# A change to a kernel

A Trainium2 kernel in raw Bass. Each change is traced through the code before it is run; then its result is given, and at the end why.

## The inputs

From the reference program:

~~~python
kernel_name = 'mk_conv_seq_d2_conv_nchw1024_d26d3c'
~~~

The reference program's inputs, by name, type and shape:

~~~text
x: float32 [2, 1024, 64, 64]
L0_conv_w1: float32 [256, 1024, 1, 1]
L0_conv_g1: float32 [256]
L0_conv_b1: float32 [256]
L0_conv_m1: float32 [256]
L0_conv_v1: float32 [256]
L0_conv_w_off: float32 [18, 256, 3, 3]
L0_conv_b_off: float32 [18]
L0_conv_w2: float32 [256, 256, 3, 3]
L0_conv_g2: float32 [256]
L0_conv_b2: float32 [256]
L0_conv_m2: float32 [256]
L0_conv_v2: float32 [256]
L0_conv_w3: float32 [1024, 256, 1, 1]
L0_conv_g3: float32 [1024]
L0_conv_b3: float32 [1024]
L0_conv_m3: float32 [1024]
L0_conv_v3: float32 [1024]
L1_conv_Wt: float32 [512, 1024]
L1_conv_Wp: float32 [512, 1024]
L1_conv_Wg: float32 [512, 1024]
L1_conv_Wz: float32 [1024, 512]
L1_conv_gn_w: float32 [1024]
L1_conv_gn_b: float32 [1024]
~~~

## The kernel

This version passes the check below. Parts that the changes do not touch are left out, as marked.

~~~python
import concourse.bass as bass
from concourse import mybir
import math
fp32 = mybir.dt.float32
f32r = mybir.dt.float32r
i32 = mybir.dt.int32
ALU = mybir.AluOpType
ACT = mybir.ActivationFunctionType
AX = mybir.AxisListType
IMGS, CIN, CMID, SIDE, CP = 2, 1024, 256, 64, 512
PIX = SIDE * SIDE
NPX = 512
CHUNKS = PIX // NPX
ALLC = IMGS * CHUNKS
ROWS = NPX // SIDE
TILES = NPX // 128
KIN, KMID, KCP = CIN // 128, CMID // 128, CP // 128
# ... lines 18 to 44 left out
GROUPS = 3 * KCP
XR = 3
ZRING = 71
NOUT = 8
ZT = KIN * CHUNKS
INBANK = IMGS * ZT - 6
# ... lines 51 to 72 left out
def corner(u, c):
    return 2 + (c if gathers(u) == 1 else (0, 2, 1, 3)[c])
def f_points():
    ends, n = [], 0
    for s in range(ALLC + 2):
        for point in range(7):
            if s == 9 and point > 3 or 10 <= s < ALLC and point > 1 or s == ALLC and point == 3:
                n += 1
            ends.append(n)
    return ends
def p_points(start):
    ends, n = [], start
    for c in range(ALLC):
        first = n
        for q in range(GROUPS):
            n = min(UNITS, first + (2 * TAPS if c else 2 * TAPS - 1) * (q + 1) // GROUPS)
            ends.append(n)
    return ends
# ... lines 91 to 98 stand in the diff
    return (r // 2 if r % 2 else 5 + r // 2) * SIDE
def o1_rows(o, k):
    at = k * O1_ROWS * SIDE
    return o[:, at:at + 12 * SIDE].rearrange("p (b c) -> p b c", b=2)[:, :, 0:4 * SIDE].rearrange("p b (m x) -> p b m x", x=SIDE)
def by_kind(o1f, k):
    return o1f[:, k, :].rearrange("p (m b x) -> p b m x", b=2, x=SIDE)
def o1_row(o, r):
    return o[:, 0:KMID * O1_ROWS * SIDE].rearrange("p (k c) -> p k c", k=KMID)[:, :, row_at(r):row_at(r) + SIDE]
def at_least(eng, sem, value):
    if value > 0:
        eng.wait_ge(sem, value)
def product(nc, out, wh, wl, xh, xl, first, last):
    nc.tensor.matmul(out, wh, xh, start=first, stop=False)
    nc.tensor.matmul(out, wh, xl, start=False, stop=False)
    return nc.tensor.matmul(out, wl, xh, start=False, stop=last)
class Memory:
    def __init__(self, nc):
        self.nc = nc
# ... lines 117 to 131 left out
def program(nc, d):
    m = Memory(nc)
    KB = 1024
    G_AT = m.region(24 * KB)
    G = [[m.put(f"g{i}_{j}", [128, 4, CMID], at=G_AT + 4 * KB * (2 * j + i)) for j in range(GD)] for i in range(2)]
    A_AT = m.region(8 * KB)
# ... lines 138 to 149 left out
    FA, FB = [m.put(f"fa{i}", [128, KIN]) for i in range(IMGS)], [m.put(f"fb{i}", [128, KIN]) for i in range(IMGS)]
    FIN = [m.put(f"fin{i}", [128, 6]) for i in range(IMGS)]
# ... lines 152 to 195 left out
    XB = [m.put(f"xb{i}", [128, 2, NPX], at=G_AT + 16 * KB + 4 * KB * i) for i in range(2)]
    XS = [m.put(f"xs{i}", [128, NPX], at=G_AT + 16 * KB + 2 * KB * i) for i in range(4)]
    TB = m.put("tb", [128, KCP, NPX], at=A_AT)
# ... lines 199 to 202 left out
    Z = [m.put(f"z{i}", [128, NPX], at=at) for i, at in enumerate(z_at)]
# ... lines 204 to 212 left out
    XT = XB + [m.put(f"xt{i}", [128, 2, NPX], at=at) for i, at in enumerate(early + [at + 4 * KB * i for i in range(4) for at in (R1, G_AT)] + late)]
# ... lines 214 to 217 left out
    RING = [BANK[i] for i in (2, 3, 4, 7)]
    YP, OP = BANK[5], BANK[6]
    def conv1_banks(s):
        return (YP, OP) if s == 1 else ACC
    ZB = [BANK[i] for i in (2, 3, 4, 7, 5, 6)]
    PT, PM = BANK[0], BANK[1]
    def o2_tiles(n):
        return (O2H, O2L) if n else (O2H0, O2L0)
    def pair_sums(p):
        return ACL0[:, 2 * p:2 * p + 2, :] if p < 2 else (AO, ACL)[p % 2]
    def transpose_bank(n, k):
        return BANK[5 + k] if n else BANK[k]
    def expansion_bank(n, o):
        return BANK[(0, 1, 5, 6)[o % 4]]
    used = []
    def sem(name):
        used.append(nc.alloc_semaphore(name))
        return used[-1]
# ... lines 236 to 247 stand in the diff
    yp_done, y_done, ys_done, op_done, off_done = (sem(n) for n in ("yp_done", "y_done", "ys_done", "op_done", "off_done"))
    sum3_done = sem("sum3_done")
    tab_chain, tab_done, tab_out, tab_last = sem("tab_chain"), sem("tab_done"), sem("tab_out"), sem("tab_last")
    tbl_in, g_in, g_used = sems("tbl_in", 3), [sems(f"g{i}_in", GD + 1) for i in range(2)], sems("g_used", 2)
    prod_done, a_done, half_done, fold_done = sem("prod_done"), sems("a_done", 2), sem("half_done"), sem("fold_done")
    st_in, wh_done, wl_done = sems("st_in", 3), sem("wh_done"), sem("wl_done")
    tr_done, o2_done, o2h_done, o2l_done = sem("tr_done"), sem("o2_done"), sem("o2h_done"), sem("o2l_done")
    xf_in, w3_done, xr_done, x1_done, x1_out = sems("xf_in", 2), sem("w3_done"), sem("xr_done"), sem("x1_done"), sems("x1_out", 2)
    x1h_done, x1l_done, k_done, mm_done = sem("x1h_done"), sem("x1l_done"), sem("k_done"), sem("mm_done")
    gs_done, pg_done, ppg_done, ts_done, t_out = sem("gs_done"), sem("pg_done"), sem("ppg_done"), sem("ts_done"), sem("t_out")
    sums_set, tot_done, totp_done, coef_done = sem("sums_set"), sem("tot_done"), sem("totp_done"), sem("coef_done")
    t_in, u_done, u2_done, yh_done, yl_done = sem("t_in"), sem("u_done"), sem("u2_done"), sem("yh_done"), sem("yl_done")
    z_done, z_ev, y_used, stat_done, ag_done = sem("z_done"), sem("z_ev"), sem("y_used"), sem("stat_done"), sem("ag_done")
    dev_done = sem("dev_done")
    shift_chain, moved_done = sem("shift_chain"), sem("moved_done")
    mu_done, var_done, fin_chain, fstd_done, fin_ready = sem("mu_done"), sem("var_done"), sem("fin_chain"), sem("fstd_done"), sem("fin_ready")
    xs_in, xb_in, sum_done, o_done, out_done = sems("xs_in", len(XS)), sems("xb_in", len(XB) + len(early)), sem("sum_done"), sem("o_done"), sems("out_done", NOUT)
    xw_in, xy_in = sem("xw_in"), sem("xy_in")
# ... lines 266 to 290 left out
    def x1_slot(j):
        return (j - ZT // 2) % len(XT)
    def x1_before(j):
        return max((i + 1 for i in range(ZT // 2, j) if x1_slot(i) == x1_slot(j)), default=ZT // 2)
    def x1_landed(j):
        slot, over_w = x1_slot(j), len(XT) - len(late)
        if slot < len(xb_in):
            return xb_in[slot], 16 * sum(1 for i in range(ZT // 2, j + 1) if x1_slot(i) == slot)
        return (xw_in, 16 * (over_w - len(xb_in))) if slot < over_w else (xy_in, 16 * len(late))
    def out_tile(i):
        return Z[i % ZRING][:] if i < INBANK else XT[x1_slot(i // 2)][:, i % 2, :]
# ... lines 302 to 312 left out
    with nc.Block() as block:
        @block.sync
        def _(sp):
            def load_x(i):
                s, q = divmod(i, 4)
                if i == 0:
                    sp.dma_start(XIN[0][:, 0, :], x_v[0][:, 0, 0:NPX]).then_inc(x0_in, 16)
                    sp.dma_start(XIN[0][:, 1, :], x_v[0][:, 1, 0:NPX]).then_inc(x_in[0], 16)
                    return
                at_least(sp, xl_done, i - XR + 1)
                sp.dma_start(XIN[i % XR][:], x_v[s // CHUNKS][:, 2 * q:2 * q + 2, s % CHUNKS * NPX:(s % CHUNKS + 1) * NPX]).then_inc(x_in[i % XR], 16)
            def store_v(s, t):
                quad = 2 * s + t // 2
                img, y = quad // QUADS, 4 * (quad % QUADS)
                for j in PARTS[t % 2]:
# ... lines 328 to 330 left out
                    sp.wait_ge(v_ev, 10 * quad + 2 * j + 2)
                    def rows(table, at, taps):
                        return table[at:at + taps * GRID].rearrange("(t r) c -> r t c", r=GRID)[y // 2 * SIDE:y // 2 * SIDE + 128]
                    if wide:
                        table, at = d["vwide"][img], HEAD + 2 * j * GRID
                        sp.dma_start(rows(table, at + wide_even(WIDE[img]), wide), vb[:, 0:wide].rearrange("p t a c -> p t (a c)")).then_inc(done, 16)
                        sp.dma_start(rows(table, at + SIDE, wide)[:, :, 0:CMID], vb[:, 0:wide, 1, :]).then_inc(done, 16)
                        sp.dma_start(rows(table, at, wide)[:, :, CMID:2 * CMID], vb[:, 0:wide, 0, :]).then_inc(done, 16)
                    if one:
                        at = HEAD + (2 * j + wide - WIDE[img]) * GRID
                        for a in range(2):
                            sp.dma_start(rows(d["vone"][img], at + a * one_odd(WIDE[img]), one), vb[:, wide:wide + one, a, :]).then_inc(done, 16)
            def stage(w):
                if stage_user(w) is not None:
                    sp.wait_ge(wl_done, stage_user(w) + 1)
                if w < 2:
                    src = d["w3"][:, w * CIN:(w + 1) * CIN]
                elif w < 2 + GROUPS:
                    src = d["wl1"][:, (w - 2) * 1024:(w - 1) * 1024]
                else:
                    src = d["wz"][:, (w - 2 - GROUPS) * 1024:(w - 1 - GROUPS) * 1024]
                sp.dma_start(STAGE[stage_slot(w)][:], src).then_inc(st_in[stage_slot(w)], 16)
            for q in range(4):
                cols = slice(512 * q, 512 * q + 512)
                sp.dma_start(W1R[:, cols], d["w1"][:, cols]).then_inc(w1_in[q], 16)
                if q < XR:
                    load_x(q)
            for dst, src in ((BN1, "bn1"), (BN2, "bn2"), (BN3, "bn3")):
                sp.dma_start(dst[:], d[src]).then_inc(bn_in, 16)
            for i in range(XR, 2 * XR):
                load_x(i)
            for j, (lo, hi) in enumerate(VGROUPS):
                if j in (2, 3):
                    load_x(2 * XR + j - 2)
                sp.dma_start(W2R[:, :, lo:hi], d["w2"][:, :, lo:hi]).then_inc(w2_in[j], 16)
# ... lines 366 to 374 stand in the diff
                sp.dma_start(d["tbl"][img][:, HALF * h:HALF * h + HALF], TAB[:]).then_inc(tab_out, 16)
            def load_xf(n, h):
                if n == 0:
                    sp.wait_ge(x_used, 4 * ALLC)
                else:
                    sp.wait_ge(x1l_done, KIN * (n - 1) + 4 * h + 4)
                    sp.wait_ge(x1_out[h], 16 * n)
                src = x_v[n // CHUNKS][:, 4 * h:4 * h + 4, n % CHUNKS * NPX:(n % CHUNKS + 1) * NPX]
                sp.dma_start(XF[:, 4 * h:4 * h + 4, :], src).then_inc(xf_in[h], 16)
            for s in range(ALLC + 1):
                if s == 0:
                    for i in range(2 * XR + 2, 2 * XR + 4):
                        load_x(i)
                if s == ALLC - 1:
                    for w in range(2):
                        stage(w)
                if s == ALLC:
                    for h in range(2):
# ... lines 393 to 400 left out
                if w in (7, 8):
                    load_xf(1, w - 7)
            for c in range(ALLC):
                n = c + 1
                if n < ALLC:
                    if c:
                        for h in range(2):
                            load_xf(n, h)
                else:
                    sp.wait_ge(g_used[1], UNITS)
                    for w in range(2 + GROUPS, 6 + GROUPS):
                        stage(w)
            def load_xs(i):
                at_least(sp, sum_done, i - len(XS) + 1)
                sp.dma_start(XS[i % len(XS)][:], d["x1"][i // KIN][:, i % KIN, :]).then_inc(xs_in[i % len(XS)], 16)
            def load_x1(j):
                slot = x1_slot(j)
                sp.wait_ge(sum_done, 2 * x1_before(j))
# ... lines 419 to 425 stand in the diff
                for i in range(n - NOUT, n):
                    sp.wait_ge(out_done[i % NOUT], 16 * (i // NOUT + 1))
            for h in range(2):
                sp.wait_ge(x1_out[h], 16 * ALLC)
            for i in range(len(XS)):
                load_xs(i)
            for i in range(ZT):
                if i + len(XS) < ZT:
                    load_xs(i + len(XS))
                store_out(i)
            for j in range(len(XT)):
                if j == len(XB):
                    all_out(ZT)
                if j == len(XB) + len(rest):
                    sp.wait_ge(yl_done, KCP * ALLC)
                if len(XB) + len(early) <= j < len(XT) - len(late):
                    sp.wait_ge(z_done, IMGS * ZT - KIN + 2 * ((j - len(XB) - len(early)) // 2) + 2)
                if j == len(XT) - len(late):
                    sp.wait_ge(z_done, IMGS * ZT)
                load_x1(ZT // 2 + j)
            for i in range(ZT, IMGS * ZT):
                store_out(i)
                j = i // 2 + len(XT)
                if i % 2 and j < ZT:
                    load_x1(j)
            all_out(IMGS * ZT)
        @block.gpsimd
        def _(pool):
# ... lines 454 to 477 left out
            for u in range(UNITS):
# ... lines 479 to 487 left out
                if t == 0:
                    pool.wait_ge(tbl_in[p % 3], 16 * (p // 3 + 1))
                for i in (1, 0):
                    g, slot = g_in[i][slot_of(u, i)], G[i][slot_of(u, i)]
                    if u == WIDER_FROM + GD:
                        pool.wait_ge(wl_done, 2 + GROUPS)
                    if slot_user(u, i) is not None:
                        pool.wait_ge(g_used[i], slot_user(u, i) + 1)
                    at = TBL[p % 3][:].bitcast(i32)
                    if gathers(u) == 1:
                        pool.indirect_dma_start(slot[:].rearrange("p a c -> p (a c)"), None, d["vwide"][img],
                                                bass.IndirectOffsetOnAxis(ap=at[:, i, tap(u), 0:1], axis=0)).then_inc(g, 16)
                    else:
                        for y in range(2):
                            pool.indirect_dma_start(slot[:, 2 * y:2 * y + 2, :].rearrange("p a c -> p (a c)"), None, d["vone"][img],
                                                    bass.IndirectOffsetOnAxis(ap=at[:, i, tap(u), y:y + 1], axis=0)).then_inc(g, 16)
                if t == 4 and p + 2 < PAIRS:
# ... lines 505 to 514 stand in the diff
                p, t = divmod(u, TAPS)
                if t == 0:
                    act.wait_ge(tbl_in[p % 3], 16 * (p // 3 + 1))
                slot = G[1][slot_of(u, 1)]
                act.wait_ge(g_in[1][slot_of(u, 1)], 16 * gather_count(u, 1))
                for c in range(4):
                    w = corner(u, c)
                    ins = nc.scalar.activation(slot[:, c, :], slot[:, c, :], ACT.Copy, scale=TBL[p % 3][:, 1, tap(u), w:w + 1])
                ins.then_inc(prod_done, 1)
            def f_gather(s, point):
                i = 7 * s + point
                for u in range(F_ENDS[i - 1] if i else 0, F_ENDS[i]):
                    if shared(u // TAPS):
                        gather(u)
            def table():
                act.wait_ge(tab_done, 4)
                act.dma_start(d["tbl"][1][:, HALF:2 * HALF], TAB[:]).then_inc(tab_last, 16)
            def split_high(w):
# ... lines 533 to 570 left out
            def o1(s):
# ... lines 572 to 577 left out
                for k in range(KMID):
                    nc.scalar.activation(O1F[:, k, :], conv1_banks(s)[k][:], ACT.Relu, bias=BI1[:, k:k + 1], scale=SC1[:, k:k + 1]).then_inc(o1_done, 1)
# ... lines 580 to 596 left out
            def o2(n):
# ... lines 598 to 603 left out
                for k in range(KMID):
                    bank = transpose_bank(n, k)
                    nc.scalar.activation(bank[:], bank[:], ACT.Relu, bias=BI2[:, k:k + 1], scale=SC2[:, k:k + 1]).then_inc(o2_done, 1)
# ... lines 607 to 614 left out
            def x1_pair(n, i):
                for k in (2 * i, 2 * i + 1):
                    act.wait_ge(xr_done, KIN * n + k + 1)
                    nc.scalar.activation(XF[:, k, :], XF[:, k, :], ACT.Relu, bias=BI3[:, k:k + 1]).then_inc(x1_done, 1)
            def store_x1(n, h):
                act.wait_ge(x1_done, KIN * n + 4 * h + 4)
                act.dma_start(d["x1"][n][:, 4 * h:4 * h + 4, :], XF[:, 4 * h:4 * h + 4, :]).then_inc(x1_out[h], 16)
# ... lines 622 to 631 left out
            act.wait_ge(bn_in, 48)
            act.wait_ge(eps_set, 1)
            nc.scalar.activation(SC1[:], BN1[:, 3, :], ACT.Sqrt, bias=EPSC[:])
            nc.scalar.activation(SC2[:], BN2[:, 3, :], ACT.Sqrt, bias=EPSC[:])
            nc.scalar.activation(SC3[:], BN3[:, 3, :], ACT.Sqrt, bias=EPSC[:]).then_inc(std_done, 1)
            for s in range(ALLC + 2):
# ... lines 638 to 664 left out
                if s == 0:
                    for j in range(2, len(VGROUPS)):
                        w2_high(j)
                    act.wait_ge(wo_in, 32)
# ... lines 669 to 708 left out
                act.wait_ge(mm_done, 3 * j + 1)
                at_least(act, ppg_done, j)
                if j == 0:
                    vb_all(act, 1)
                n = j % (CHUNKS * KCP)
                nc.scalar.activation(GS[:], RING[3 * j % 4][:], ACT.Copy, accum_out=GSUM[j // (CHUNKS * KCP)][:, n:n + 1]).then_inc(gs_done, 1)
            def t_evict(j):
                act.wait_ge(mm_done, 3 * j + 3)
                at_least(act, t_out, 16 * j)
                nc.scalar.activation(TS[:], RING[(3 * j + 2) % 4][:], ACT.Copy).then_inc(ts_done, 1)
            def store_t(j):
                act.wait_ge(ts_done, j + 1)
                act.dma_start(d["t"][j // KCP][:, j % KCP, :], TS[:]).then_inc(t_out, 16)
            def p_gather(c, q, first):
                i = GROUPS * c + q
                at = P_ENDS[i - 1] if i else F_ENDS[-1]
                for u in range(at, min(at + 1, P_ENDS[i])) if first else range(at + 1, P_ENDS[i]):
                    if shared(u // TAPS):
# ... lines 727 to 733 stand in the diff
            def y_high(zc, k):
                act.wait_ge(u2_done, KCP * zc + k + 1)
                if zc == 0 and k == 0:
                    for h in range(2):
                        act.wait_ge(x1_out[h], 16 * ALLC)
                    act.wait_ge(x1l_done, KIN * ALLC)
                if zc and k < KCP - 1:
                    act.wait_ge(y_used, (KCP - 1) * (zc - 1) + k + 1)
                elif zc:
                    act.wait_ge(z_done, KIN * zc)
                nc.scalar.activation(YH[:, k, :], TB[:, k, :], ACT.Identity, bias=COEF[zc // CHUNKS][:, 0:1]).then_inc(yh_done, 1)
            for k in range(KIN):
                x1_high(0, k)
            for h in range(2):
                store_x1(0, h)
            split_high(4)
            for c in range(ALLC):
                n = c + 1
# ... lines 752 to 780 left out
                    if n < ALLC:
                        for k in range(4 * (q - 10), 4 * (q - 10) + 4):
                            x1_high(n, k)
                    p_gather(c, q, True)
                    p_gather(c, q, False)
            t_evict(KCP * ALLC - 1)
            store_t(KCP * ALLC - 1)
            def z_evict(i):
                act.wait_ge(z_done, i + 1)
                if i == 3 * KIN * KCP // 2:
                    act.wait_ge(t_out, 16 * KCP * ALLC)
                if i >= ZRING:
                    act.wait_ge(out_done[(i - ZRING) % NOUT], 16 * ((i - ZRING) // NOUT + 1))
                nc.scalar.activation(Z[i % ZRING][:], ZB[i % 6][:], ACT.Copy).then_inc(z_ev, 1)
            def first_std():
                act.wait_ge(var_done, 1)
                nc.scalar.activation(FIN[0][:, 4:5], PM[:, 1:2], ACT.Sqrt, scale=1.0 / 128, bias=EPSC[:]).then_inc(fstd_done, 1)
            def second_std():
# ... lines 799 to 807 stand in the diff
                    for kk in range(KCP):
# ... lines 809 to 820 stand in the diff
        @block.vector
        def _(v):
            def add_products(u, t, p, h):
                slot = G[1][slot_of(u, 1)][:].rearrange("p a c -> p (a c)")
                acc = A[:, 2:4, :].rearrange("p a c -> p (a c)")
                steps = (TAPS - 1) * (p - ALONE) + t
                if t == 0 and h == 1:
                    return
                if h == 0:
                    v.wait_ge(prod_done, prod_count(u))
                if t == 0:
                    at_least(v, fold_done, p)
                    nc.vector.tensor_tensor(acc, slot[:, 0:2 * CMID], slot[:, 2 * CMID:4 * CMID], ALU.add).then_inc(g_used[1], 1)
                elif h == 0:
                    v.wait_ge(g_used[1], u)
                    nc.vector.tensor_tensor(acc, acc, slot[:, 0:2 * CMID], ALU.add).then_inc(half_done, 1)
                else:
                    v.wait_ge(half_done, steps)
                    nc.vector.tensor_tensor(acc, acc, slot[:, 2 * CMID:4 * CMID], ALU.add).then_inc(g_used[1], 1)
            def corner_sum(u, i, c, t, p):
# ... lines 841 to 844 left out
                if t == 0 and c < 2:
                    at_least(v, fold_done, p)
                    nc.vector.tensor_scalar(acc, slot[:, c, :], scale, None, ALU.mult).then_inc(a_done[i], 1)
# ... lines 848 to 852 left out
                ins = nc.vector.scalar_tensor_tensor(out=acc, in0=slot[:, c, :], scalar=scale, in1=acc, op0=ALU.mult, op1=ALU.add)
# ... lines 854 to 873 left out
            def fold(p, u):
# ... lines 875 to 881 left out
                nc.vector.tensor_tensor(sums[:, 0, :], A[:, 0, :], A[:, 1, :], ALU.add)
# ... lines 883 to 885 left out
                nc.vector.tensor_tensor(sums[:, 1, :], A[:, 2, :], A[:, 3, :], ALU.add).then_inc(fold_done, 1)
# ... lines 887 to 913 left out
                    v.wait_ge(halo_h, halo_h_count(s))
                    nc.vector.tensor_tensor(o1_row(O1L[rp], ROWS + 1), O1F[:, :, 0:SIDE], o1_row(O1H[rp], ROWS + 1).bitcast(fp32),
                                            ALU.subtract).then_inc(halo_l, 1)
                    nc.vector.tensor_copy(o1_row(O1L[r], 0), o1_row(O1L[rp], ROWS).bitcast(fp32)).then_inc(halo_l, 1)
                else:
                    for part in (O1H, O1L):
                        nc.vector.memset(o1_row(part[r], 0).bitcast(fp32), 0.0).then_inc(halo_l, 1)
                if s % CHUNKS == CHUNKS - 1:
                    for part in (O1H, O1L):
                        nc.vector.memset(o1_row(part[r], ROWS + 1).bitcast(fp32), 0.0).then_inc(halo_l, 1)
            def chain(i, part):
                count = sum(27 + (8 if WIDE[k // 2] < TAPS else 0) for k in range(i)) + (0, 13, 23)[part]
                def link(ins):
                    nonlocal count
                    count += 1
                    ins.then_inc(tab_chain, 1)
                    v.wait_ge(tab_chain, count)
                return link
# ... lines 932 to 938 stand in the diff
                link(nc.vector.tensor_scalar(POS[:], POS[:], -1.0, float(SIDE), ALU.max, ALU.min))
                link(nc.vector.tensor_copy(FLI[:], POS[:]))
                link(nc.vector.tensor_copy(FLF[:], FLI[:]))
                link(nc.vector.tensor_tensor(GTT[:], FLF[:], POS[:], ALU.subtract))
                link(nc.vector.tensor_scalar(GTT[:], GTT[:], 0.0, None, ALU.is_gt))
                link(nc.vector.tensor_tensor(FLF[:], FLF[:], GTT[:], ALU.subtract))
                link(nc.vector.tensor_tensor(POS[:], POS[:], FLF[:], ALU.subtract))
                link(nc.vector.tensor_scalar(GTT[:], POS[:], -1.0, 1.0, ALU.mult, ALU.add))
                link(nc.vector.scalar_tensor_tensor(out=GTT[:], in0=FLF[:], scalar=0.0, in1=GTT[:], op0=ALU.is_ge, op1=ALU.mult))
                link(nc.vector.scalar_tensor_tensor(out=GTT[:], in0=FLF[:], scalar=SIDE - 1.0, in1=GTT[:], op0=ALU.is_le, op1=ALU.mult))
                link(nc.vector.scalar_tensor_tensor(out=POS[:], in0=FLF[:], scalar=SIDE - 2.0, in1=POS[:], op0=ALU.is_le, op1=ALU.mult))
            halves = [a[:].rearrange("p t o -> p (t o)")[:, n:n + HALF * TAPS].rearrange("p (t k) -> p t k", k=TAPS)
                      for a in (GTT, POS, FLI) for n in (0, HALF * TAPS)]
            ix, half, place, over, whole = halves[0:5]
            fy, fx = (FLF[:].rearrange("p t (k c) -> p t k c", c=2)[:, :, :, c] for c in range(2))
            def table_weights(i):
                link = chain(i, 1)
                hi, lo = (a[:].rearrange("p t (k c) -> p t k c", c=2) for a in (POS, GTT))
                at_least(v, tab_out, 16 * i)
                for c, (a, b) in enumerate(((lo, lo), (hi, lo), (lo, hi), (hi, hi))):
                    link(nc.vector.tensor_tensor(TAB[:, :, :, 2 + c], a[:, :, :, 0], b[:, :, :, 1], ALU.mult))
                link(nc.vector.tensor_scalar(half, fy, 0.5, 0.5, ALU.mult, ALU.add))
# ... lines 961 to 965 left out
            def table_entries(i):
                img, link = i // 2, chain(i, 2)
                w, ints = WIDE[img], TAB[:].bitcast(i32)
                def index(column, taps, by_place, by_row, more):
                    at, row, col = ix[:, :, taps], fy[:, :, taps], fx[:, :, taps]
                    link(nc.vector.scalar_tensor_tensor(out=at, in0=place[:, :, taps], scalar=float(by_place), in1=BASEI[:, img, :, taps], op0=ALU.mult, op1=ALU.add))
                    link(nc.vector.scalar_tensor_tensor(out=at, in0=row, scalar=float(by_row), in1=at, op0=ALU.mult, op1=ALU.add))
                    link(nc.vector.scalar_tensor_tensor(out=at, in0=col, scalar=float(more), in1=at, op0=ALU.add, op1=ALU.add))
# ... lines 974 to 986 left out
            def residual_pair(n, i):
                for k in (2 * i, 2 * i + 1):
                    v.wait_ge(w3_done, KIN * n + k + 1)
                    v.wait_ge(xf_in[k // 4], 16 * (n + 1))
                    nc.vector.scalar_tensor_tensor(out=XF[:, k, :], in0=expansion_bank(n, k)[:], scalar=SC3[:, k:k + 1], in1=XF[:, k, :],
                                                   op0=ALU.mult, op1=ALU.add).then_inc(xr_done, 1)
# ... lines 993 to 999 left out
            def offs(s):
# ... lines 1001 to 1006 left out
                nc.vector.tensor_tensor(SUM3[:], SUM3[:], rows[:, :, 64:OFFM], ALU.add).then_inc(sum3_done, 1)
                v.wait_ge(sum3_done, 2 * s + 2)
                nc.vector.tensor_reduce(OFFS[:, at:at + TILES, :], SUM3[:].rearrange("p t (g o) -> p t o g", o=NOFF), AX.X, ALU.add).then_inc(off_done, 1)
# ... lines 1010 to 1026 left out
            for sc, bn in ((SC1, BN1), (SC2, BN2), (SC3, BN3)):
                nc.vector.tensor_tensor(sc[:], sc[:], bn[:, 0, :], ALU.mult).then_inc(bn_chain, 1)
            for i, (sc, bi, bn) in enumerate(((SC1, BI1, BN1), (SC2, BI2, BN2), (SC3, BI3, BN3))):
                v.wait_ge(bn_chain, 4 + i if i == 0 else 6)
                nc.vector.tensor_tensor(bi[:], sc[:], bn[:, 2, :], ALU.mult).then_inc(bi_step, 1)
# ... lines 1032 to 1094 left out
            def taylor(j):
# ... lines 1096 to 1100 left out
                nc.vector.tensor_tensor_reduce(out=GS[:], in0=p[:], in1=GS[:], scale=1.0, scalar=SUMS[img][:, 0, o:o + 1], op0=ALU.mult,
                                               op1=ALU.add, accum_out=SUMS[img][:, 0, o:o + 1]).then_inc(pg_done, 1)
                v.wait_ge(pg_done, j + 1)
                nc.vector.tensor_tensor_reduce(out=GS[:], in0=p[:], in1=GS[:], scale=1.0, scalar=SUMS[img][:, 1, o:o + 1], op0=ALU.mult,
                                               op1=ALU.add, accum_out=SUMS[img][:, 1, o:o + 1]).then_inc(ppg_done, 1)
# ... lines 1106 to 1110 left out
            def coefficients(img):
                v.wait_ge(totp_done, img + 1)
                for i in range(3):
                    ins = nc.vector.tensor_scalar(COEF[img][:, i:i + 1], PT[:, 3 * img + i:3 * img + i + 1], ALPHA2[i], None, ALU.mult)
                ins.then_inc(coef_done, 1)
            def y_square(zc, k):
                v.wait_ge(u_done, KCP * zc + k + 1)
                nc.vector.tensor_tensor(TB[:, k, :], UB[k % 2][:], TB[:, k, :], ALU.mult).then_inc(u2_done, 1)
            def y_low(zc, k):
                v.wait_ge(yh_done, KCP * zc + k + 1)
                nc.vector.scalar_tensor_tensor(out=YL[:, k, :], in0=TB[:, k, :], scalar=COEF[zc // CHUNKS][:, 0:1], in1=YH[:, k, :].bitcast(fp32),
                                               op0=ALU.add, op1=ALU.subtract).then_inc(yl_done, 1)
# ... lines 1123 to 1158 left out
            def stats(i):
                if i < INBANK:
                    v.wait_ge(z_ev, i + 1)
                    z = Z[i % ZRING]
# ... lines 1163 to 1165 left out
                nc.vector.bn_stats(ZST[:, i % ZT, :], z[:]).then_inc(stat_done, 1)
            def first_mean():
                f = FIN[0]
                v.wait_ge(stat_done, ZT)
                nc.vector.bn_aggr(f[:, 0:2], ZST[:]).then_inc(ag_done, 1)
                v.wait_ge(mu_done, 1)
                nc.vector.tensor_scalar(f[:, 2:3], PM[:, 0:1], 1.0 / 128, None, ALU.mult).then_inc(fin_chain, 1)
# ... lines 1173 to 1175 left out
                nc.vector.tensor_tensor(f[:, 3:4], f[:, 3:4], f[:, 3:4], ALU.mult).then_inc(fin_chain, 1)
                v.wait_ge(fin_chain, 3)
                nc.vector.tensor_tensor(f[:, 3:4], f[:, 3:4], f[:, 1:2], ALU.add).then_inc(dev_done, 1)
            def most_mean():
                v.wait_ge(stat_done, IMGS * ZT - KIN)
                nc.vector.bn_aggr(AGG[0][:], ZST[:, 0:ZT - KIN, :]).then_inc(ag_done, 1)
            def most_moved():
                v.wait_ge(mu_done, 2)
                nc.vector.tensor_scalar(SHIFT[:, 0:1], PM[:, 2:3], 1.0 / 128, None, ALU.mult).then_inc(shift_chain, 1)
# ... lines 1185 to 1187 left out
                nc.vector.scalar_tensor_tensor(out=SHIFT[:, 2:3], in0=SHIFT[:, 1:2], scalar=SHIFT[:, 1:2], in1=AGG[0][:, 1:2],
                                               op0=ALU.mult, op1=ALU.add).then_inc(shift_chain, 1)
                v.wait_ge(shift_chain, 3)
                nc.vector.tensor_scalar(MOVED[0][:], SHIFT[:, 1:3], float(CHUNKS - 1), None, ALU.mult).then_inc(moved_done, 1)
            def second_mean():
                f, moved = FIN[1], MOVED[1]
                v.wait_ge(stat_done, IMGS * ZT)
                nc.vector.bn_aggr(AGG[1][:], ZST[:, ZT - KIN:ZT, :]).then_inc(ag_done, 1)
# ... lines 1196 to 1198 left out
                nc.vector.scalar_tensor_tensor(out=moved[:, 1:2], in0=moved[:, 0:1], scalar=moved[:, 0:1], in1=AGG[1][:, 1:2],
                                               op0=ALU.mult, op1=ALU.add).then_inc(moved_done, 1)
                v.wait_ge(var_done, 2)
                nc.vector.tensor_scalar(f[:, 0:1], PM[:, 4:5], 1.0 / (128 * CHUNKS), None, ALU.mult)
                nc.vector.tensor_scalar(f[:, 1:2], PM[:, 4:5], -1.0 / (128 * CHUNKS), None, ALU.mult).then_inc(shift_chain, 1)
                v.wait_ge(shift_chain, 4)
                nc.vector.scalar_tensor_tensor(out=f[:, 3:4], in0=f[:, 0:1], scalar=f[:, 1:2], in1=EPSC[:],
                                               op0=ALU.mult, op1=ALU.add).then_inc(shift_chain, 1)
                nc.vector.tensor_tensor(f[:, 2:3], f[:, 0:1], SHIFT[:, 0:1], ALU.add).then_inc(shift_chain, 1)
                v.wait_ge(shift_chain, 6)
            def fin_scale(img):
                f = FIN[img]
                v.wait_ge(fstd_done, img + 1)
                nc.vector.reciprocal(f[:, 5:6], f[:, 4:5]).then_inc(fin_chain, 1)
                v.wait_ge(fin_chain, 3 * img + 4)
                nc.vector.tensor_scalar(FA[img][:], GN[:, 0, :], f[:, 5:6], None, ALU.mult).then_inc(fin_chain, 1)
                v.wait_ge(fin_chain, 3 * img + 5)
                nc.vector.tensor_scalar(FB[img][:], FA[img][:], f[:, 2:3], None, ALU.mult).then_inc(fin_chain, 1)
                v.wait_ge(fin_chain, 3 * img + 6)
                nc.vector.tensor_tensor(FB[img][:], GN[:, 1, :], FB[img][:], ALU.subtract).then_inc(fin_ready, 1)
# ... lines 1219 to 1234 stand in the diff
                    for kk in range(KCP):
                        y_low(zc + 1, kk)
                if i == 2:
# ... lines 1238 to 1245 stand in the diff
                if i == ZT + 3:
                    fin_scale(0)
                if i == IMGS * ZT - KIN:
                    most_mean()
                if i == IMGS * ZT - KIN + 3:
# ... lines 1251 to 1256 stand in the diff
        def _(pe):
            def conv1(s, q):
                i = 4 * s + q
                if s == 0:
                    pe.wait_ge(w1l_done, q + 1)
                elif q == 0 and s > 1:
                    pe.wait_ge(o1_done, KMID * s)
                if i:
                    pe.wait_ge(xl_done, i + 1)
                for kk in range(2):
                    k = 2 * q + kk
                    if i == 0:
                        pe.wait_ge((x0l_done, xl_done)[kk], 1)
                    for c in range(KMID):
                        at = k * CMID + 128 * c
                        last = product(nc, conv1_banks(s)[c][:], W1H[:, at:at + 128], W1L[:, at:at + 128], XH[i % XR][:, kk, :], XL[i % XR][:, kk, :], k == 0, k == KIN - 1)
                last.then_inc(x_used, 1)
            def taps(s, t):
# ... lines 1275 to 1289 left out
                            nc.tensor.matmul(out, oh, W2L[:, k, lo:hi], start=False, stop=False)
                            last = nc.tensor.matmul(out, ol, W2H[:, k, lo:hi], start=False, stop=k == KMID - 1)
                        last.then_inc(v_done, 1)
            def offsets(s):
                r, after = s % 2, s + 1 if s % CHUNKS < CHUNKS - 1 else s
                if s == 0:
                    pe.wait_ge(wol_done, 1)
                    pe.wait_ge(o1_done, KMID * 2)
                at_least(pe, halo_h, halo_h_count(after))
                pe.wait_ge(halo_l, halo_l_count(after))
                at_least(pe, ys_done, s)
                for b in range(2):
                    out = YP[0:OFFM, :].rearrange("p (m b x) -> p b m x", b=2, x=SIDE)[:, b]
                    for i in range(6):
                        at = i // 3 * O1_ROWS * SIDE + row_at(i % 3 + b)
                        for part, w in ((O1H, WOA), (O1L, WOB)):
                            last = nc.tensor.matmul(out, w[:, i, :], part[r][:, at:at + 4 * SIDE].rearrange("p (m x) -> p m x", x=SIDE),
                                                    start=i == 0 and w is WOA, stop=i == 5 and w is WOB)
# ... lines 1308 to 1314 stand in the diff
                    last = nc.tensor.transpose(OP[:, t * OFFM:(t + 1) * OFFM], Y[:].rearrange("p r c -> p (r c)")[:, 128 * t:128 * t + 128],
                                               IDENT[0:OFFM, 0:OFFM])
# ... lines 1317 to 1323 stand in the diff
                if i == 0:
                    at_least(pe, xr_done, KIN * n)
                if i % 2 == 0:
                    pe.wait_ge(fold_done, 2 * n + i // 2 + 1)
                for k in range(KMID):
                    tile = pair_sums(2 * n + i // 2)[:, i % 2, 128 * k:128 * k + 128]
                    last = nc.tensor.transpose(transpose_bank(n, k)[:, 128 * i:128 * i + 128], tile, IDENT[:])
                last.then_inc(tr_done, 1)
            def expand_pair(n, i):
                high, low = o2_tiles(n)
                if n == 0 and i == 0:
                    pe.wait_ge(wl_done, 2)
                if i == 0:
                    pe.wait_ge(o2l_done, KMID * (n + 1))
                if n == CHUNKS + 1 and i == 0:
                    pe.wait_ge(coef_done, 1)
                for o in (2 * i, 2 * i + 1):
                    at_least(pe, xr_done, KIN * n + o - 3)
# ... lines 1342 to 1420 left out
            def z_pair(zc, i):
                for t in (i, i + 1):
                    at_least(pe, z_ev, t - 5)
                for k in range(KCP):
                    pe.wait_ge(yl_done, KCP * zc + k + 1)
# ... lines 1426 to 1471 left out
def build(nc, d):
# ... lines 1473 to 1477 left out
    d["x1"] = [dram(f"x1_{n}", [128, KIN, NPX]) for n in range(ALLC)]
# ... lines 1479 to 1523 left out
~~~

## The check

Each version is built for the chip and then run in the instruction-level simulator with its race detector on. The run must end, and the outputs must be finite and agree with the reference within bounds. A version can fail by a data race, a semaphore race, a deadlock, NaN or inf, wrong values, a read of memory that it has not written, or a refusal by the build. The simulator fills memory that was never written with NaN and refuses most reads of bytes that still belong to an earlier tile.

## Change 1, to the kernel above

~~~diff
--- before.py
+++ after.py
@@ -91,8 +91,6 @@
 F_ENDS = f_points()
 P_ENDS = p_points(F_ENDS[-1])
 ENDS = F_ENDS + P_ENDS
-def adds_by(x):
-    return max(0, min(64, max(x - 3, (4 * x - 19) // 3)))
 O1_ROWS = ROWS + 2
 O1_SIZE = KMID * O1_ROWS * SIDE + 128
 def row_at(r):
@@ -236,12 +234,13 @@
     def sems(name, n):
         return [sem(f"{name}{i}") for i in range(n)]
     w1_in, w2_in = sems("w1_in", 4), sems("w2_in", len(VGROUPS))
-    wo_in, bn_in, tabc_in, cst_in = (sem(n) for n in ("wo_in", "bn_in", "tabc_in", "cst_in"))
+    wo_in, bn_in, tables_in = (sem(n) for n in ("wo_in", "bn_in", "tables_in"))
     eps_set, std_done, bn_chain = sem("eps_set"), sem("std_done"), sem("bn_chain")
     bi_step = sem("bi_step")
     pad_set, pad_out = sem("pad_set"), sem("pad_out")
     w1h_done, w1l_done, woh_done, wol_done, w2h_done, w2l_done = (sem(n) for n in ("w1h_done", "w1l_done", "woh_done", "wol_done", "w2h_done", "w2l_done"))
     x_in, xh_done, xl_done, x_used = sems("x_in", XR), sem("xh_done"), sem("xl_done"), sem("x_used")
+    tn_in, scaled = sem("tn_in"), sem("scaled")
     x0_in, x0h_done, x0l_done = sem("x0_in"), sem("x0h_done"), sem("x0l_done")
     o1_done, o1h_done, o1l_done, halo_h, halo_l = (sem(n) for n in ("o1_done", "o1h_done", "o1l_done", "halo_h", "halo_l"))
     v_done, v_ev, vb_out = sem("v_done"), sem("v_ev"), [sems(f"vb_out{i}_", NVB) for i in range(IMGS)]
@@ -366,9 +365,9 @@
             for dst, src in ((WO, "woff"), (WOH, "woffh")):
                 sp.dma_start(dst[:], d[src]).then_inc(wo_in, 16)
             for dst, src in ((BASE, "base"), (BOFF, "boff"), (BASEI, "basei")):
-                sp.dma_start(dst[:], d[src]).then_inc(tabc_in, 16)
+                sp.dma_start(dst[:], d[src]).then_inc(tables_in, 16)
             for dst, src in ((IDENT, "ident"), (ONES, "ones"), (GN, "gn")):
-                sp.dma_start(dst[:], d[src]).then_inc(cst_in, 16)
+                sp.dma_start(dst[:], d[src]).then_inc(tables_in, 16)
             def table(i):
                 img, h = divmod(i, 2)
                 sp.wait_ge(tab_done, i + 1)
@@ -419,7 +418,10 @@
                 sp.dma_start(XT[slot][:], d["x1"][j // 4][:, 2 * (j % 4):2 * (j % 4) + 2, :]).then_inc(x1_landed(j)[0], 16)
             def store_out(i):
                 n, k = i // KIN % CHUNKS, i % KIN
-                sp.wait_ge(o_done, i + 1)
+                if i < ZT:
+                    sp.wait_ge(sum_done, i + 1)
+                else:
+                    sp.wait_ge(o_done, i - ZT + 1)
                 at_least(sp, out_done[i % NOUT], 16 * (i // NOUT))
                 sp.dma_start(out_v[i // (KIN * CHUNKS)][:, k, n * NPX:(n + 1) * NPX], out_tile(i)).then_inc(out_done[i % NOUT], 16)
             def all_out(n):
@@ -505,10 +507,23 @@
                     load_tbl(p + 2)
             pool.wait_ge(fold_done, PAIRS)
             pool.wait_ge(g_used[0], UNITS)
-            for zc in range(ALLC):
+            for zc in range(2):
                 pool.wait_ge(t_out, 16 * KCP * (zc + 1))
                 at_least(pool, yl_done, KCP * zc)
                 pool.dma_start(TB[:], d["t"][zc]).then_inc(t_in, 16)
+            def scale_first(i):
+                k = i % KIN
+                nc.gpsimd.tensor_scalar(Z[i][:], Z[i][:], FA[0][:, k:k + 1], FB[0][:, k:k + 1], ALU.mult, ALU.add).then_inc(scaled, 1)
+            def add_first(i):
+                pool.wait_ge(scaled, i + 1)
+                pool.wait_ge(xs_in[i % len(XS)], 16 * (i // len(XS) + 1))
+                nc.gpsimd.tensor_tensor(Z[i][:], Z[i][:], XS[i % len(XS)][:], ALU.add).then_inc(sum_done, 1)
+            pool.wait_ge(fin_ready, 1)
+            scale_first(0)
+            for i in range(ZT):
+                if i + 1 < ZT:
+                    scale_first(i + 1)
+                add_first(i)
         @block.scalar
         def _(act):
             def gather(u):
@@ -727,7 +742,10 @@
                         gather(u)
             def y_scale(zc, k):
                 img = zc // CHUNKS
-                act.wait_ge(t_in, 16 * (zc + 1))
+                if zc < 2:
+                    act.wait_ge(t_in, 16 * (zc + 1))
+                else:
+                    act.wait_ge(tn_in, 16 * (zc - 1))
                 act.wait_ge(coef_done, img + 1)
                 at_least(act, u2_done, KCP * zc + k - 1)
                 nc.scalar.activation(UB[k % 2][:], TB[:, k, :], ACT.Identity, bias=COEF[img][:, 1:2], scale=COEF[img][:, 2:3]).then_inc(u_done, 1)
@@ -799,9 +817,13 @@
                 act.wait_ge(var_done, 2)
                 act.wait_ge(shift_chain, 5)
                 nc.scalar.activation(FIN[1][:, 4:5], PM[:, 5:6], ACT.Sqrt, scale=1.0 / (128 * CHUNKS), bias=FIN[1][:, 3:4]).then_inc(fstd_done, 1)
+            def load_t(zc):
+                act.wait_ge(t_out, 16 * KCP * (zc + 1))
+                act.wait_ge(yl_done, KCP * zc)
+                act.dma_start(TB[:], d["t"][zc]).then_inc(tn_in, 16)
             def fin(i):
                 act.wait_ge(sum_done, i + 1)
-                nc.scalar.activation(out_tile(i), out_tile(i), ACT.Identity, bias=FB[i // ZT][:, i % KIN:i % KIN + 1]).then_inc(o_done, 1)
+                nc.scalar.activation(out_tile(i), out_tile(i), ACT.Identity, bias=FB[1][:, i % KIN:i % KIN + 1]).then_inc(o_done, 1)
             for i in range(IMGS * ZT):
                 zc, k = divmod(i, KIN)
                 if zc + 1 < ALLC and k == KIN - 2:
@@ -809,12 +831,12 @@
                         y_high(zc + 1, kk)
                 if i < INBANK:
                     z_evict(i)
+                if zc + 2 < ALLC and k == KIN - 2:
+                    load_t(zc + 2)
                 if zc + 1 < ALLC and 2 <= k < 2 + KCP:
                     y_scale(zc + 1, k - 2)
                 if i == ZT + 3:
                     first_std()
-                for j in range(adds_by(i - ZT - 2), adds_by(i - ZT - 1)):
-                    fin(j)
             second_std()
             for i in range(ZT, IMGS * ZT):
                 fin(i)
@@ -932,7 +954,7 @@
             def table_places(i):
                 h, link = i % 2, chain(i, 0)
                 if i == 0:
-                    v.wait_ge(tabc_in, 48)
+                    v.wait_ge(tables_in, 96)
                 v.wait_ge(off_done, 4 * i + 4)
                 link(nc.vector.tensor_tensor(POS[:], OFFS[:], BOFF[:], ALU.add))
                 link(nc.vector.tensor_tensor(POS[:], BASE[:, HALF * h:HALF * h + HALF, :], POS[:], ALU.add))
@@ -1219,16 +1241,12 @@
                 v.wait_ge(fin_ready, img + 1)
             def add_x1(i):
                 j, k = i // 2, i % KIN
-                if i < ZT:
-                    v.wait_ge(xs_in[i % len(XS)], 16 * (i // len(XS) + 1))
-                    x1 = XS[i % len(XS)][:]
-                else:
-                    v.wait_ge(*x1_landed(j))
-                    x1 = XT[x1_slot(j)][:, i % 2, :]
+                v.wait_ge(*x1_landed(j))
+                x1 = XT[x1_slot(j)][:, i % 2, :]
                 z = Z[i % ZRING] if i < INBANK else ZB[i % 6]
-                nc.vector.scalar_tensor_tensor(out=out_tile(i), in0=z[:], scalar=FA[i // ZT][:, k:k + 1], in1=x1,
+                nc.vector.scalar_tensor_tensor(out=out_tile(i), in0=z[:], scalar=FA[1][:, k:k + 1], in1=x1,
                                                op0=ALU.mult, op1=ALU.add).then_inc(sum_done, 1)
-            v.wait_ge(cst_in, 48)
+            v.wait_ge(tables_in, 96)
             for i in range(IMGS * ZT):
                 zc, k = divmod(i, KIN)
                 if zc + 1 < ALLC and k == KIN - 2:
@@ -1238,8 +1256,6 @@
                     coefficients(1)
                 if i == ZT:
                     first_mean()
-                for j in range(adds_by(i - ZT - 1), adds_by(i - ZT)):
-                    add_x1(j)
                 stats(i)
                 if zc + 1 < ALLC and 2 <= k < 2 + KCP:
                     y_square(zc + 1, k - 2)
@@ -1251,6 +1267,7 @@
                     most_moved()
             second_mean()
             fin_scale(1)
+            v.wait_ge(sum_done, ZT)
             for i in range(ZT, IMGS * ZT):
                 add_x1(i)
         @block.tensor
@@ -1308,7 +1325,7 @@
                 last.then_inc(yp_done, 1)
             def select(s):
                 if s == 0:
-                    pe.wait_ge(cst_in, 48)
+                    pe.wait_ge(tables_in, 96)
                 pe.wait_ge(ys_done, s + 1)
                 at_least(pe, off_done, s)
                 for t in range(TILES):
@@ -1317,7 +1334,7 @@
                 last.then_inc(op_done, 1)
             def transposes(n, i):
                 if n == 0 and i == 0:
-                    pe.wait_ge(cst_in, 48)
+                    pe.wait_ge(tables_in, 96)
                     pe.wait_ge(o1_done, KMID * ALLC)
                 if n == 1 and i == 0:
                     pe.wait_ge(off_done, ALLC)
~~~

### Trace

1. Hunks in order.
 - `adds_by` is removed.
 - `tabc_in` and `cst_in` become `tables_in`; `tn_in` and `scaled` are added.
 - SP: six constant loads increment `tables_in`. `store_out` waits on `sum_done` for i < 64, else on `o_done` at i-63.
 - Pool: only two `TB` loads remain; `scale_first` and `add_first` work in place on `Z[0..63]`, reading `FA[0]`, `FB[0]` and `XS`.
 - ScalarE: `y_scale` waits on `tn_in` from zc 2; `load_t` is new; `fin` is left only for i >= 64.
 - VectorE: waits of 96; `add_x1` only for i >= 64; a wait `sum_done` >= ZT.
 - TensorE: two waits become 96.

2. Constants: ALLC = 16, KIN = 8, KCP = 4, ZT = 64, IMGS*ZT = 128, INBANK = 122, ZRING = 71, NOUT = 8, four XS slots.

3. `tables_in`: can a wait pass with one constant still in flight? Six DMAs times 16 is 96, and every printed wait asks for 96, so all must land. The six are issued back to back with no wait between them, so the earlier users merely wait a little longer. The Trainium skill's DMA page says only the full count means that all data has landed; 96 is the full count.

4. Semaphore budget: minus two, plus one, plus two gives a net increase of one. The full total cannot be formed, since `VGROUPS` and `NVB` stand in omitted lines. Uses of the dropped names in omitted lines cannot be checked either.

5. `TB` loads. Pool does zc 0 and 1; `t_in` reaches 32, and `y_scale` asks for 16 and 32. ScalarE calls `load_t(zc + 2)` at k = 6 while zc + 2 < 16, so for chunks 2 to 15: 14 loads, `tn_in` up to 224. `y_scale(2)` asks for 16*(2-1) = 16, and `y_scale(15)` for 224. The first call stands at i = 6 and its user at i = 10, the last at i = 110 with its user at i = 114. Counts and places agree.

6. Can `load_t` overwrite `TB` under a reader? It waits `yl_done` >= 4*zc. For zc = 2 that is 8, both chunks 0 and 1 through `y_low`. `y_low` waits `yh_done`, `y_high` waits `u2_done`, and `y_square` waits `u_done`. So `y_scale`, `y_square`, `y_high` and `y_low` have all finished with the slot. The earlier load is ordered by the `t_in` or `tn_in` wait in that same chain, so two loads never share `tn_in` in flight. The DRAM source is covered by `t_out` >= 64*(zc+1), and ScalarE has issued all `t` stores before this loop.

7. Does ScalarE block for ever in `load_t`? At i = 6 it has issued `y_high(1, ...)` and `z_evict(6)`. VectorE reaches its own i = 6 after `stats(5)` and `y_square(1, 3)`, which need `z_ev` 6 and `u_done` 8. ScalarE gave both at i = 5 or before. VectorE then runs `y_low(1, ...)`, giving `yl_done` 8. At i = 70 VectorE must first pass `fin_scale(0)` at 67, fed by `first_std` at ScalarE's i = 67. The last case, i = 110, waits `yl_done` 60 and repeats the same pattern. No cycle there.

8. Z ring: `z_evict(71)` waits `out_done[0]` >= 16, that is, store 0. The chain is `sum_done` 1, `add_first(0)`, `scaled` 1, `fin_ready` 1, then `fin_scale(0)` at VectorE i = 67. Pool must first leave its two `TB` loads; the second needs only `t_out` 128 and `yl_done` 4. That is why a Pool loop over all 16 chunks would have been dangerous, and the move to ScalarE takes that wait away. The last ring case, `z_evict(121)`, needs store 50, with nothing later than i = 67 behind it. SP alternates `load_xs(i + 4)` at `sum_done` i+1 with `store_out(i)`, so it keeps pace.

9. Pool operands. `Z`, `XS`, `FA` and `FB` are all SBUF, so the PSUM ban does not apply; all are fp32 and the scalars are [128, 1]. `FA[0]` and `FB[0]` are written before `fin_ready` 1, since `FB` follows `FA` through `fin_chain`. `Z[0..63]` was written by ScalarE; VectorE's `stats` waited on `z_ev`, and `fin_ready` comes after the aggregation over all 64 statistics. So the in-place scale follows both writer and reader.

10. Pool order for i = 0: scale 0, scale 1, add 0; add 0 waits `scaled` >= 1. The Trainium skill's GPSIMD page warns that successive Pool instructions are not a barrier between its cores. Here the same-tile dependency carries a real wait, i+1, up to 64 at i = 63. Scale i+1 and add i touch different tiles.

11. XS: `add_first(i)` waits `xs_in[i % 4]` at 16*(i//4 + 1), 16 for i = 0 and 256 for i = 63. The reload waits `sum_done` >= i-3, the previous user's add. Write-after-read is closed.

12. Can `sum_done` be met by mixed increments? Pool gives 1 to 64. VectorE waits `sum_done` >= 64 before its first `add_x1`, so values 65 to 128 are its own. SP's `load_x1` asks for at least 2*32 = 64. `o_done` now starts at tile 64: SP asks for 1 at i = 64 and 64 at i = 127, matching 64 `fin` calls.

13. Removed ordering: formerly `all_out(64)` implied that ScalarE had reached about i = 118, because `adds_by(53)` = 64. It now implies Pool and the stores, and ScalarE and VectorE only to about i = 67. Does an `XT` slot loaded after it lose cover? XB reuses the XS bytes, covered by `sum_done` 64. The `rest` slots follow `all_out(ZT)`; their addresses are in omitted lines. The ring needs slots 0 to 50 again for tiles 71 to 121, which leaves 51 to 63 free after their stores, which `all_out(64)` does cover. Later slots carry explicit `yl_done` 64 or `z_done` waits. No printed line shows an unprotected slot.

14. Values: z*FA + FB + x1 equals the former z*FA + x1 followed by Identity with bias FB. `FA[1]` and `FB[1]` serve i = 64 to 127 only. Indices for chunk and k are unchanged.

15. Weighing: the riskiest new access is `load_t` overwriting `TB`, closed by `act.wait_ge(yl_done, KCP * zc)`. The Pool in-place pair is closed by `pool.wait_ge(scaled, i + 1)`. What remains is unseen: the semaphore total, the `rest` addresses and stale names. On the printed lines the version should pass.

Verdict before the run: it passes the check (chance of passing: 77 in 100).

### Result

The version passed the check. It also gave the right result on a Trainium2 chip.

## Why change 1 passed

A near version failed with a data race:

~~~text
RaceCondition: Single-core race (core 0)
READ(z0_175) without proper synchronization with prior op WRITE(z0_175) which is Pool instruction #694, but this READ is only synchronized with Pool instructions through #5.
Prior Instruction I-4353 :  PL TensorScalarPtr wait:S[fin_ready]>=1 out=[dt.float32@z0_175_set:[[512, 128], [1, 512]]] in=[dt.float32@z0_175_set:[[512, 128], [1, 512]], dt.float32@fa0_74_set:[[8, 128], [1, 1]], dt.float32@fb0_76_set:[[8, 128], [1, 1]]] op0=AluOpType.mult reverse0=False op1=AluOpType.add reverse1=False apply_transpose=False is_tensor_scalar_addr=False is_scalar_tensor_tensor=False is_tensor_tensor_scan=False negate_second_output=False 
[cut]
~~~

From that version to this one (the hunks that bear on the fault; 6 others are left out):

~~~diff
--- before.py
+++ after.py
@@ -241,5 +241,5 @@
     w1h_done, w1l_done, woh_done, wol_done, w2h_done, w2l_done = (sem(n) for n in ("w1h_done", "w1l_done", "woh_done", "wol_done", "w2h_done", "w2l_done"))
     x_in, xh_done, xl_done, x_used = sems("x_in", XR), sem("xh_done"), sem("xl_done"), sem("x_used")
-    tn_in = sem("tn_in")
+    tn_in, scaled = sem("tn_in"), sem("scaled")
     x0_in, x0h_done, x0l_done = sem("x0_in"), sem("x0h_done"), sem("x0l_done")
     o1_done, o1h_done, o1l_done, halo_h, halo_l = (sem(n) for n in ("o1_done", "o1h_done", "o1l_done", "halo_h", "halo_l"))
@@ -512,12 +512,17 @@
                 at_least(pool, yl_done, KCP * zc)
                 pool.dma_start(TB[:], d["t"][zc]).then_inc(t_in, 16)
-            def finish_first(i):
+            def scale_first(i):
                 k = i % KIN
-                nc.gpsimd.tensor_scalar(Z[i][:], Z[i][:], FA[0][:, k:k + 1], FB[0][:, k:k + 1], ALU.mult, ALU.add)
+                nc.gpsimd.tensor_scalar(Z[i][:], Z[i][:], FA[0][:, k:k + 1], FB[0][:, k:k + 1], ALU.mult, ALU.add).then_inc(scaled, 1)
+            def add_first(i):
+                pool.wait_ge(scaled, i + 1)
                 pool.wait_ge(xs_in[i % len(XS)], 16 * (i // len(XS) + 1))
                 nc.gpsimd.tensor_tensor(Z[i][:], Z[i][:], XS[i % len(XS)][:], ALU.add).then_inc(sum_done, 1)
             pool.wait_ge(fin_ready, 1)
+            scale_first(0)
             for i in range(ZT):
-                finish_first(i)
+                if i + 1 < ZT:
+                    scale_first(i + 1)
+                add_first(i)
         @block.scalar
         def _(act):
~~~

The riskiest new place is the in-place pair on Pool: `scale_first(i)` writes `Z[i]`, and `add_first(i)` reads it on the same engine. Between them stand `.then_inc(scaled, 1)` and `pool.wait_ge(scaled, i + 1)`. Only Pool's scale increments `scaled`, once per tile in order, so value i + 1 means that scale i has completed. Issuing scale i + 1 before add i puts another tile's work in front of the wait.

The near version's `finish_first` issued `tensor_scalar` on `Z[i]` with no increment, and its `tensor_tensor` waited only on `xs_in`, which orders the XS load and not the scale. The message names that scale on `z0_175`, waiting `fin_ready` >= 1, as the prior write, Pool instruction #694, and says the read is covered only through Pool #5. The reader is cut; it is likely the `tensor_tensor` of the same tile.

The rule comes from the message together with the repair: program order alone does not order a Pool read after a Pool write for the checker; a wait on the write's semaphore does.

The other new risk, `load_t` over `TB`, holds by `act.wait_ge(yl_done, KCP * zc)`. The near version on a chip: not run.

The trace in hindsight. The forecast was right. Step 10 decided it: it paired scale and add through `scaled`, i + 1, up to 64 at i = 63. The recount agrees: 14 `load_t` calls to `tn_in` 224, `yl_done` 60 at i = 110, store 50 for `z_evict(121)`, `xs_in` 256 at i = 63, and `adds_by(53)` = 64 at i = 118. Steps 4 and 13 leaned on left-out lines: the semaphore total, stale names and the `rest` addresses. The passing result settles these for the build and the checker, and the right result on a chip agrees.

To carry over. When work moves to Pool as two instructions in place on one tile, look for an increment on the first and a wait for that count before the second; a wait on the other operand's load does not order the pair.
